# A change to a kernel

A Trainium2 kernel in raw Bass. Each change is traced through the code before it is run; then its result is given, and at the end why.

## The inputs

The reference program's inputs, by name, type and shape:

~~~text
L0_attn_x: float32 [16, 1024, 256]
L0_attn_q_w: float32 [256, 256]
L0_attn_q_b: float32 [256]
L0_attn_k_w: float32 [256, 256]
L0_attn_k_b: float32 [256]
L0_attn_v_w: float32 [256, 256]
L0_attn_v_b: float32 [256]
L0_attn_o_w: float32 [256, 256]
L0_attn_o_b: float32 [256]
L0_ffn_w_gate: float32 [704, 256]
L0_ffn_w_up: float32 [704, 256]
L0_ffn_w_down: float32 [256, 704]
L0_c: float32 [16, 256]
L0_wmod: float32 [256, 1536]
~~~

## The kernel

This version passes the check below. Parts that the changes do not touch are left out, as marked.

~~~python
import itertools
import math
from contextlib import ExitStack
import concourse.bass as bass
from concourse import mybir
ALU = mybir.AluOpType
ACT = mybir.ActivationFunctionType
AX = mybir.AxisListType
F32 = mybir.dt.float32
BF16 = mybir.dt.bfloat16
I32 = mybir.dt.int32
U32 = mybir.dt.uint32
P = 128
BANK = 512
B, S, D = 16, 1024, 256
H, HD = 16, 16
G = 4
NG = H // G
T = S // P
C = D // P
FF = 704
FH = FF // 2
GU = 2 * FF // P
FC = -(-FF // P)
BLOCK = 16
EPS = 1e-5
SPLIT = 6 * HD
KS = SPLIT + 6
KT = KS + 3
Q_PARTS = (0, 0, 0, 1, 1, 2)
K_PARTS = (0, 1, 2, 0, 1, 0)
VW = HD + 1
# ... lines 33 to 37 left out
PART_SLOT = (0, 1, 2, 0)
P_SLOTS = 3
NPAIR = T // 2
STEPS = [(kt, c) for c in range(2) for kt in range((c + 1) * T // 2)]
NS = len(STEPS)
TILES = [(0, 0, 4), (1, 0, 4), (2, 0, 2), (2, 2, 2), (3, 0, 2), (3, 2, 2)] + [(qt, h, 1) for qt in range(4, T) for h in range(G)]
NT = len(TILES)
FIRST, LAST = (0, T // 2), (T // 2 - 1, NS - 1)
DIAGONAL = [s for s, (kt, c) in enumerate(STEPS) if c == kt // (T // 2)]
def together(s):
    return max(1, BANK // span(s)[1]) if span(s)[1] in (P, 2 * P) else 1
def jobs_of(s):
    return G // together(s)
def tile_pitch(heads, w):
    return BANK if heads == 2 else w
# ... lines 53 to 56 left out
def cols(w):
    return max(0.42e-3 * w, 0.1)
class Plan:
    RINGS = {"A": ("PE", "ACT"), "D": ("PE", "DVE"), "Q": ("DVE", "POOL")}
    BANKS, AHEAD = 8, {"A": 4, "D": 3, "Q": 2}
    def __init__(self):
        self.jobs, self.order = {}, {e: [] for e in ("PE", "ACT", "DVE", "POOL", "SP")}
        self.bank, self.before, self.holder = {}, {}, {}
    def add(self, engine, event, cost, due, *after, lag=0.06, ring=None, takes=None, lock=None, banks=0, holder=None):
        self.jobs[engine, event] = (cost, due, [a for a in after if a], lag, ring, takes, lock, banks)
        if banks:
            self.holder[event] = holder or (self.RINGS[ring][1], event)
# ... lines 69 to 150 left out
def plan():
    p = Plan()
    L = 240.0
    def pe(event, cost, due, *after, ring, on, takes_cost, then=(), lock=None, banks=1):
        p.add("PE", event, cost, due, *after, lag=0.22, ring=ring, lock=lock, banks=banks)
        p.add(on, event, takes_cost, due, ("PE", event), *then, takes=ring)
    def projections(b, at):
# ... lines 158 to 171 stand in the diff
                due = at + (0.12 + 0.12 * u) * L
                pe(("U", b, u, hf), 1.75, due, ("ACT", ("TR", b, 0, hf)), ("ACT", ("TR", b, 1, hf)), last, ring="A", on="ACT",
                   takes_cost=0.7, then=(("POOL", ("SPL", b, u - 2)),) if u >= 2 else ())
                last = ("PE", ("U", b, u, hf))
            free = [("SP", ("MOVE", b, 0, g)) for g in (0, 1)] if u == 3 else \
                [("SP", ("MOVE", b - 1, (3, 1, 2)[u], g)) for g in ((2, 3), (0, 1), (2, 3))[u]]
            p.add("POOL", ("SPL", b, u), 6.5, due, ("ACT", ("U", b, u, 0)), ("ACT", ("U", b, u, 1)),
                  ("POOL", ("SPL", b, u - 1)) if u else ("POOL", ("SPL", b - 1, 3)), *free)
        for u, g in ((0, 0), (1, 0), (0, 1), (1, 1), (2, 2), (3, 2), (2, 3), (3, 3)):
            p.add("SP", ("MOVE", b, u, g), 3.9, at + (g + 1) * L / NG, ("POOL", ("SPL", b, u)),
# ... lines 182 to 196 stand in the diff
                   then=(("DVE", ("SM", b, g - 1) if g else ("SM", b - 1, NG - 1)),) if j == 0 else ())
                last = ("PE", ("S", b, g, j))
                n += heads * w
            old = ("MT", b, g - 1) if g else ("MT", b - 1, NG - 1)
            p.add("DVE", ("SM", b, g), 1.5, due, ("DVE", ("S", b, g, NT - 1)), ("DVE", old))
# ... lines 202 to 204 left out
    def attention(b, at):
        n, last = 0, ("PE", ("T", b - 1, NG - 1, NS - 1, jobs_of(NS - 1) - 1))
        for g in range(NG):
            for s in range(NS):
                w = span(s)[1]
                heads = together(s)
# ... lines 211 to 217 stand in the diff
                    last = ("PE", ("T", b, g, s, i))
# ... lines 219 to 225 stand in the diff
                    p.add("ACT", ("CO", b, g, c), 0.6, due, ("PE", ("PV", b, g, s)), ("SP", ("NUM", *past)), ("SP", ("DEN", *past)))
            normalise(b, g, due)
    def normalise(b, g, due):
        old = (b, g - 1) if g else (b - 1, NG - 1)
        done = [("ACT", ("CO", b, g, c)) for c in range(2)]
# ... lines 231 to 237 left out
    def weights():
        for n in range(GU // 2 + 1):
            p.add("DVE", ("WQ", 0, n), 5.1, 60.0 + 16.0 * n, ("DVE", ("WQ", 0, n - 1)), ring=None)
            pe(("WT", 0, n), 1.1, 66.0 + 16.0 * n, ("DVE", ("WQ", 0, n)), ("PE", ("WT", 0, n - 1)), ring="A", on="ACT", takes_cost=0.6)
        p.add("SP", ("DOWN", 0), 0.7, 120.0, ("PE", ("WT", 0, 3)), ("DVE", ("WQ", 0, GU // 2)), lag=5.0)
        for m in range(C):
            p.add("DVE", ("WQ", 0, GU // 2 + 1 + m), 6.3, 160.0 + 16.0 * m, ("SP", ("DOWN", 0)), ("DVE", ("WQ", 0, GU // 2 + m)))
# ... lines 245 to 256 stand in the diff
            p.add("SP", ("XIN", b, r), 0.7, at + L * (r + 2) / NPAIR, ("SP", ("OUT", b - 1, r)) if b else ("PE", ("WD", 0, C - 1, 1)), lag=3.0)
            p.add("POOL", ("FOLD", b, r), 1.3, at + L * (r + 2) / NPAIR, ("SP", ("XIN", b, r)), ("POOL", ("OB", b)),
                  ("POOL", ("FOLD", b, r - 1)) if r else None)
    def feed_forward(b, at):
# ... lines 261 to 274 stand in the diff
            pe(("XT", b, r), 0.55, due + 8, ("POOL", ("XQ", b, r)), ("PE", ("UP", *tile(2 * r - 3))),
               ring="A", on="ACT", takes_cost=0.59)
            for t in (2 * r, 2 * r + 1):
                late = due + 10 + 0.5 * every * (t % 2)
                for k in range(2):
                    pe(("GA", b, t, k), 1.2, due + 10 + k, ("ACT", ("XT", b, r)), ("PE", ("HT", *tile(2 * r - 1), 1)),
                       ("PE", ("GA", b, t, 0)) if k else (("PE", ("GA", b, t - 1, 1)) if t % 2 else None),
                       ring="A", on="ACT", takes_cost=1.8 if 2 * (t % 2) + k in (0, 3) else 0.5,
                       lock=((b, r), t % 2 == 1 and k == 1))
                pe(("UP", b, t), 2.4, late + 2, ("PE", ("GA", b, t, 1)), ("PE", ("UP", *tile(t - 1))), ring="D", on="DVE",
                   takes_cost=0.95, banks=2, then=(("ACT", ("GA", b, t, 1)),))
                p.add("DVE", ("HR", b, t), 1.75, late + 4, ("DVE", ("UP", b, t)), ("DVE", ("HQ", *tile(t - 1))))
                p.add("DVE", ("HQ", b, t), 3.15, late + 6, ("DVE", ("HR", b, t)), ring="Q")
                p.add("POOL", ("HQ", b, t), 3.4, late + 8, ("DVE", ("HQ", b, t)), takes="Q")
                for k in range(2):
                    pe(("HT", b, t, k), 0.55 if k == 0 else 0.3, late + 12, ("POOL", ("HQ", b, t)),
                       ("PE", ("HT", b, t, 0)) if k else None, ("PE", ("DN", *tile(t - 2))), ring="A", on="ACT",
                       takes_cost=0.59 if k == 0 else 0.38)
                pe(("DN", b, t), 2.75, late + 14, ("ACT", ("HT", b, t, 1)), ("PE", ("DN", *tile(t - 1))), ring="D", on="DVE",
                   takes_cost=0.47, then=(("POOL", ("RES", *tile(t - 2))),))
                p.add("POOL", ("RES", b, t), 0.8, late + 16, ("DVE", ("DN", b, t)), ("POOL", ("RES", *tile(t - 1))))
# ... lines 296 to 307 left out
NUMBER = {r: {e: n for n, e in enumerate(setup + PLAN.rings[r], 1)} for r, setup in (("A", SETUP_A), ("D", SETUP_D), ("Q", []))}
def adaln_block(nc, x, wq, bq, wk, bk, wv, bv, wo, bo, w_gu, w_down, cond, w_mod, out):
# ... lines 310 to 313 left out
    with ExitStack() as ctx:
        def sb(name, shape, dt=F32):
            return ctx.enter_context(nc.sbuf_tensor(name, shape, dt))
        def sem(name):
            return ctx.enter_context(nc.semaphore(name))
        banks = ctx.enter_context(nc.psum_tensor("banks", [P, Plan.BANKS * BANK], F32))
        qa = [sb(f"qa{g}", [P, G, S], BF16) for g in range(NG)]
        ka = [sb(f"ka{g}", [P, G, S], BF16) for g in range(NG)]
# ... lines 322 to 324 left out
        va = sb("va", [P, T, H, VW])
        xa = sb("xa", [P, T, D])
        xa_flat = xa[:, :, :].rearrange("p t f -> p (t f)")
        qk = [xa_flat[:, n * S:(n + 1) * S] for n in range(2)]
        xr = sb("xr", [P, T, D])
# ... lines 330 to 336 left out
        cb_row, sb_row, gb_row = (ffn_rows[:, n, :] for n in range(3))
        obg = sb("obg", [P, D])
        xb = [sb(f"xb{n}", [P, 2 * D]) for n in range(2)]
        xqT = [sb(f"xqT{n}", [P, C, 2 * P]) for n in range(2)]
        hid = [sb(f"hid{n}", [P, FC * P]) for n in range(2)]
        tm = [sb(f"tm{n}", [P, FF]) for n in range(2)]
        hqT = [sb(f"hqT{n}", [P, FC, P]) for n in range(2)]
        delta = [sb(f"delta{n}", [P, D]) for n in range(2)]
        wqT, wkT, wvT, woT, wog = (sb(n, [P, C, D]) for n in ("wqT", "wkT", "wvT", "woT", "wog"))
# ... lines 346 to 358 stand in the diff
        top_parts = sb("top_parts", [P, 3, G * T], BF16)
        topT = [sb(f"topT{n}", [3 * G * T, P], BF16) for n in range(2)]
        amax, inv = ({k: sb(n + k, [P, w // BLOCK]) for k, w in (("X", 2 * D), ("H", FF))} for n in ("amax", "inv"))
        scales = {k: [sb(f"scale{k}{n}", [P, w // BLOCK]) for n in range(2)] for k, w in (("X", 2 * D), ("H", FF))}
        tiniest = sb("tiniest", [P, FF // BLOCK])
# ... lines 364 to 375 left out
        pos_b = arena[:, 10 * D:14 * D]
        ones = arena[:, 14 * D:18 * D]
        a_full, a_free = sem("a_full"), sem("a_free")
        d_full, d_free = sem("d_full"), sem("d_free")
        pv_done = sem("pv_done")
# ... lines 381 to 391 stand in the diff
        top_ready = sem("top_ready")
        top_in = [sem(f"top_in{g}") for g in range(NG)]
        rounded, gridded, quant_done = (sem(n) for n in ("rounded", "gridded", "quant_done"))
        x2_done = sem("x2_done")
        vector_step = sem("vector_step")
        w_in = [sem(f"w_in{n}") for n in range(5)]
        pool_set, mask_set, ident_set, tiny_set, slope_in, cs_ready = (
            sem(n) for n in ("pool_set", "mask_set", "ident_set", "tiny_set", "slope_in", "cs_ready"))
        banks_clear, pad_clear, rows_out = sem("banks_clear"), sem("pad_clear"), sem("rows_out")
        ones_set, pos_ready, key_rows = sem("ones_set"), sem("pos_ready"), sem("key_rows")
        norm_ready, mod_ready, static_rows, wq_ready = (sem(n) for n in ("norm_ready", "mod_ready", "static_rows", "wq_ready"))
# ... lines 403 to 405 left out
        def bank(event):
            first, number = PLAN.bank[event]
            return banks[:, first * BANK:(first + number) * BANK]
        in_a, in_d, in_q = NUMBER["A"], NUMBER["D"], NUMBER["Q"]
        block = ctx.enter_context(nc.Block())
        @block.sync
        def _(sp):
            sp.dma_start(c_sb[:, :], cond).then_inc(w_in[0], 16)
            sp.dma_start(w_mod_sb, w_mod[0:P, :]).then_inc(w_in[0], 16)
            sp.dma_start(w_mod_sb2, w_mod[P:2 * P, :]).then_inc(w_in[0], 16)
            sp.dma_start(xa[:, :, :], x[0].rearrange("(t p) f -> p t f", p=P)).then_inc(x_in, 16)
            for dst, src in ((wqT, wq), (wkT, wk)):
                sp.dma_start(dst[:, :, :], src.rearrange("(c p) n -> p c n", p=P)).then_inc(w_in[2], 16)
            for dst, src in ((bqc, bq), (bkc, bk)):
                sp.dma_start(dst[:, :], src).then_inc(w_in[2], 16)
            sp.wait_ge(tiny_set, 1)
            sp.dma_start(slope_col[SPLIT:KS, :], slope_row[0:1, 0:6, :]).then_inc(slope_in, 16)
            sp.dma_start(is_a[SPLIT:KS, :], slope_row[0:1, 6, 0:6]).then_inc(slope_in, 16)
# ... lines 424 to 431 stand in the diff
                         w_gu[8 * P:GU * P, :].rearrange("(n p) k -> p n k", p=P)).then_inc(w_in[1], 16)
            sp.wait_ge(mod_ready, 1)
            for n, src in enumerate((2, 4, 3, 5)):
                sp.dma_start(rows_dram[:, n * D:(n + 1) * D], mod[:, src, :]).then_inc(rows_out, 16)
            sp.wait_ge(rows_out, 64)
            def batch_tiles(a, b, r):
                return a[b].rearrange("(t p) f -> p t f", p=P)[:, 2 * r:2 * r + 2, :]
            for e in PLAN.order["SP"]:
                kind, b = e[0], e[1]
                if kind == "GROW":
                    if b:
                        sp.wait_ge(wog_ready, b)
                    sp.dma_start(ga_row[:, :], rows_dram[b:b + 1, 0:D].broadcast_to((P, D))).then_inc(ga_in, 16)
                elif kind == "FROW":
                    if b:
                        sp.wait_ge(x2_done, b * T)
# ... lines 448 to 519 left out
        def _(pe):
# ... lines 521 to 526 left out
            def open_banks(e, a=(), d=()):
                for sem, number, setup, read in ((a_free, in_a, SETUP_A, a), (d_free, in_d, SETUP_D, d)):
                    before = [number.get(o, 0) if o else len(setup) for o in PLAN.before[e]]
                    done = max(before + [number[r] for r in read])
                    if done:
                        pe.wait_ge(sem, done)
                copied = [(o[1] * NG + o[2]) * 2 + o[3] + 1 for o in PLAN.before[e] if o and o[0] == "CO"]
                if copied:
                    pe.wait_ge(o_free, max(copied))
                return bank(e)
            def setup():
# ... lines 538 to 546 left out
                for n in range(3):
                    ps = open_setup(("MM", n))
                    for c, w in enumerate((w_mod_sb, w_mod_sb2)):
                        mm = pe.matmul(ps[0:B, 0:BANK], csT[:, c, :], w[:, n * BANK:(n + 1) * BANK], start=(c == 0), stop=(c == C - 1))
# ... lines 551 to 553 left out
                for k in range(2 * C):
                    src = mod[:, 1 - k // C, (k % C) * P:(k % C + 1) * P]
                    mm = pe.transpose(ps[:, k * B:(k + 1) * B], src, ident[0:B, 0:B])
                mm.then_inc(a_full, 1)
            def run():
                for e in PLAN.order["PE"]:
                    kind, b = e[0], e[1]
                    if kind == "T":
# ... lines 562 to 564 left out
                        heads = together(s)
                        ps = open_banks(e)
                        if s == 0 and j == 0:
                            pe.wait_ge(top_in[g], b * 16 + 16)
                        if heads == G:
                            pe.matmul(ps[:, :], identb[:, :], maskT[:, :].unsqueeze(1).broadcast_to((P, G, P)),
                                      start=True, stop=False, skip_group_check=True)
# ... lines 572 to 581 stand in the diff
                        kt, c = STEPS[s]
                        q0, w = span(s)
                        if s in FIRST:
# ... lines 585 to 591 stand in the diff
                                           probs[:, s % P_SLOTS, h, 0:w], start=s in FIRST,
                                           stop=s in LAST, skip_group_check=True)
                        mm.then_inc(pv_done, 1)
                    elif kind == "S":
                        _, _, g, j = e
                        qt, h0, heads = TILES[j]
                        w = (qt + 1) * P
                        ps = open_banks(e)
                        if j == 0:
                            for u in (2 * (g // 2), 2 * (g // 2) + 1):
                                pe.wait_ge(part_in[u, g], b * 96 + 96)
                            if b == 0:
                                pe.wait_ge(static_rows, G * g + G)
                                pe.wait_ge(key_rows, g + 1)
                        triangle = mask[:, S - P:S]
# ... lines 607 to 622 stand in the diff
                        pe.wait_ge(top_ready, b * NG + e[2] + 1)
                        pe.transpose(ps[0:3 * G * T, 0:P // 2].bitcast(BF16),
                                     top_parts[:, :, :].rearrange("p a n -> p (a n)"), identb[:, :]).then_inc(d_full, 1)
                    elif kind == "TR":
                        _, _, c, hf = e
                        ps = open_banks(e)
                        pe.wait_ge(xn_ready, b * 2 + hf + 1)
                        for t in range(4):
                            mm = pe.transpose(ps[:, t * P:(t + 1) * P], xa[:, 4 * hf + t, c * P:(c + 1) * P], ident[:, :])
                        mm.then_inc(a_full, 1)
                    elif kind == "U":
                        _, _, u, hf = e
# ... lines 635 to 637 left out
                        for c in range(C):
                            mm = pe.matmul(ps[:, :], w[:, c, m * P:(m + 1) * P], featT[:, c, hf * BANK:(hf + 1) * BANK],
                                           start=(c == 0), stop=(c == C - 1))
                        mm.then_inc(a_full, 1)
                    elif kind == "WT":
# ... lines 643 to 646 left out
                        for c in range(C):
                            for j in range(tiles):
                                a = 2 * n + j
                                src = wraw[:, a * D:(a + 1) * D] if a < 8 else wraw2[:, (a - 8) * D:(a - 7) * D]
                                mm = pe.transpose(ps[:, (c * tiles + j) * P:(c * tiles + j + 1) * P],
                                                  src[:, c * P:(c + 1) * P], ident[:, :])
                        mm.then_inc(a_full, 1)
                    elif kind == "WD":
                        _, _, m, k = e
                        ps = open_banks(e)
                        pe.wait_ge(wq_ready, GU // 2 + 2 + m)
                        for j in range(4 if k == 0 else FC - 4):
                            a = m * FF + (4 * k + j) * P
                            z = min(a + P, (m + 1) * FF)
                            mm = pe.transpose(ps[0:z - a, j * P:(j + 1) * P], wraw[:, a:z], ident[:, :])
                        mm.then_inc(a_full, 1)
                    elif kind == "V":
                        half = e[2]
                        if b == 0:
                            pe.wait_ge(w_in[4], 16 * 4)
                        ps = open_banks(e, a=[("TR", b, c, half) for c in range(C)])
                        for t in range(4):
# ... lines 669 to 674 stand in the diff
                        ps = open_banks(e)
                        if r == 0:
                            pe.wait_ge(normal, b * C + C)
                            pe.wait_ge(wog_ready, b + 1)
                        for j in range(2):
                            t = 2 * r + j
                            for c in range(C):
                                mm = pe.matmul(ps[:, j * D:(j + 1) * D], onT[:, c, t * P:(t + 1) * P], wog[:, c, :],
                                               start=(c == 0), stop=(c == C - 1))
                        mm.then_inc(d_full, 1)
                    elif kind == "XT":
# ... lines 686 to 688 left out
                        for c in range(C):
                            for j in range(2):
                                k = 2 * c + j
                                mm = pe.transpose(ps[:, k * P:(k + 1) * P], xb[r % 2][:, j * D + c * P:j * D + (c + 1) * P],
                                                  ident[:, :])
                        mm.then_inc(a_full, 1)
                    elif kind in ("GA", "UP"):
                        t = e[2]
                        src = xqT[(t // 2) % 2][:, :, (t % 2) * P:(t % 2 + 1) * P]
# ... lines 698 to 729 left out
        def _(act):
# ... lines 731 to 739 left out
            def run():
                for e in PLAN.order["ACT"]:
                    kind, b = e[0], e[1]
                    if kind == "CO":
                        _, _, g, c = e
                        n = b * NG + g
                        act.wait_ge(pv_done, n * NS + LAST[c] + 1)
# ... lines 747 to 749 left out
                        nc.scalar.copy(oT[:, c * BANK:(c + 1) * BANK], bank(("PV", b, g, FIRST[c]))).then_inc(o_free, 1)
                        continue
                    if kind == "KROW":
                        g = e[2]
                        act.wait_ge(pos_ready, 1)
                        act.wait_ge(ones_set, g + 1)
# ... lines 756 to 764 stand in the diff
                        if (b, g, s, j) == (0, 0, 0, 0):
                            act.wait_ge(rows_out, 64)
                            act.wait_ge(static_rows, H)
                        if j == 0 and (b * NG + g) * NS + s >= P_SLOTS:
                            act.wait_ge(pv_done, (b * NG + g) * NS + (s - P_SLOTS + 1))
                        act.wait_ge(a_full, full)
                        nc.scalar.activation(probs[:, s % P_SLOTS, j * heads:(j + 1) * heads, 0:w],
                                             ps[:, 0:heads * w].rearrange("p (h q) -> p h q", h=heads), ACT.Exp).then_inc(a_free, 1)
                    elif kind == "TR":
                        _, _, c, hf = e
                        act.wait_ge(a_full, full)
                        nc.scalar.activation(featT[:, c, hf * BANK:(hf + 1) * BANK], ps[:, :], ACT.Identity,
                                             bias=modc[:, C + c, b:b + 1], scale=modc[:, c, b:b + 1]).then_inc(a_free, 1)
                    elif kind == "U":
                        _, _, u, hf = e
# ... lines 780 to 783 left out
                        bias, factor = (bqc, 1.0 / math.sqrt(HD)) if name == "q" else (bkc, 1.0)
                        nc.scalar.activation(qk[u % 2][:, hf * BANK:(hf + 1) * BANK], ps[:, :], ACT.Identity,
                                             bias=bias[:, m:m + 1], scale=factor).then_inc(a_free, 1)
# ... lines 787 to 820 left out
        def _(pool):
# ... lines 822 to 850 left out
            def split(b, u):
                dst = parts[PART_SLOT[u]]
# ... lines 853 to 859 left out
                pool.wait_ge(a_free, max(in_a["U", b, u, hf] for hf in range(2)))
                done = b * 4 + u + 1
                nc.gpsimd.tensor_scalar(dst[:, 0, :], qk[u % 2], 1.0, 1.0, ALU.mult, ALU.mult).then_inc(high_done, 1)
                pool.wait_ge(high_done, done)
                nc.gpsimd.tensor_tensor(qk[u % 2], qk[u % 2], dst[:, 0, :], ALU.subtract).then_inc(rest_done, 1)
                pool.wait_ge(rest_done, done)
                nc.gpsimd.tensor_scalar(dst[:, 1, :], qk[u % 2], 1.0, 1.0, ALU.mult, ALU.mult).then_inc(mid_done, 1)
                pool.wait_ge(mid_done, done)
                nc.gpsimd.tensor_tensor(dst[:, 2, :], qk[u % 2], dst[:, 1, :], ALU.subtract).then_inc(split_done, 1)
            def run():
                for e in PLAN.order["POOL"]:
                    kind, b = e[0], e[1]
                    if kind == "SPL":
                        split(b, e[2])
                    elif kind == "OB":
                        pool.wait_ge(ga_in, b * 16 + 16)
# ... lines 876 to 882 stand in the diff
                            pool.wait_ge(d_full, in_d["O", b - 1, NPAIR - 1])
                        nc.gpsimd.tensor_tensor(wog[:, :, :], woT[:, :, :],
                                                ga_row[:, :].unsqueeze(1).broadcast_to((P, C, D)), ALU.mult).then_inc(wog_ready, 1)
                    elif kind == "FOLD":
                        t = 2 * e[2]
                        pool.wait_ge(obg_ready, b + 1)
                        pool.wait_ge(xr_in[e[2]], b * 16 + 16)
                        nc.gpsimd.tensor_tensor(xr[:, t:t + 2, :], xr[:, t:t + 2, :],
                                                obg[:, :].unsqueeze(1).broadcast_to((P, 2, D)), ALU.add).then_inc(folded, 1)
# ... lines 892 to 909 left out
                    elif kind == "RES":
                        t = e[2]
                        pool.wait_ge(d_free, in_d["DN", b, t])
                        nc.gpsimd.tensor_tensor(xr[:, t, :], xr[:, t, :], delta[t % 2][:, :], ALU.add).then_inc(x2_done, 1)
            run()
        @block.vector
        def _(dve):
            steps = itertools.count(1)
            def step(ins):
                ins.then_inc(vector_step, 1)
                dve.wait_ge(vector_step, next(steps))
            def rsqrt(k):
                var, y = mv[k][:, :, 1], rs[k][:, :]
                v, a = ve[:, :], tn[:, :]
                step(nc.vector.tensor_scalar(v, var, EPS, None, ALU.add))
                step(nc.vector.tensor_scalar(y.bitcast(I32), v.bitcast(I32), -0.5, RSQRT_GUESS, ALU.mult, ALU.add))
                for _ in range(3):
# ... lines 927 to 932 stand in the diff
                step(ins)
                for t in range(t0, t0 + n):
                    ins = nc.vector.bn_aggr(mv[k][:, t, :], stats[:, t, :])
                step(ins)
            def normal_rows(tiles):
                for t in tiles:
                    ins = nc.vector.tensor_scalar(xa[:, t, :], xa[:, t, :], mv[0][:, t, 0:1], rs[0][:, t:t + 1],
                                                  ALU.subtract, ALU.mult)
                ins.then_inc(xn_ready, 1)
# ... lines 942 to 961 left out
            def run():
                for e in PLAN.order["DVE"]:
# ... lines 964 to 987 left out
                    elif kind == "MT":
# ... lines 989 to 993 left out
                        dve.wait_ge(d_full, in_d[e])
                        nc.vector.tensor_copy(topT[g % 2][:, :],
                                              bank(e)[0:3 * G * T, 0:P // 2].bitcast(BF16)).then_inc(d_free, 1)
# ... lines 997 to 1000 left out
                            dve.wait_ge(rsums_out, 16 * n)
                        nc.vector.reciprocal(rsums[:, :], sums[:, :]).then_inc(rsums_ready, 1)
                    elif kind == "N1":
                        dve.wait_ge(x_in, b * 16 + 16)
# ... lines 1005 to 1012 stand in the diff
                            nc.vector.tensor_scalar(qa[g][SPLIT:KS, i, :], ones[SPLIT:KS, :],
                                                    slope_col[SPLIT:KS, g * G + i:g * G + i + 1], None, ALU.mult).then_inc(static_rows, 1)
                    elif kind == "WQ":
                        n = e[2]
                        if n <= GU // 2:
                            dve.wait_ge(w_in[1], 32)
                            w = 2 * D if 2 * n + 1 < GU else D
                            tile = wraw[:, 2 * n * D:2 * n * D + w] if n < 4 else wraw2[:, (2 * n - 8) * D:(2 * n - 8) * D + w]
                        else:
                            dve.wait_ge(w_in[3], 16)
                            m, w = n - GU // 2 - 1, FF
# ... lines 1024 to 1044 stand in the diff
                        dve.wait_ge(folded, b * NPAIR + r + 1)
                        dve.wait_ge(d_full, in_d[e])
                        nc.vector.tensor_tensor(tile, bank(e)[:, 0:2 * D].rearrange("p (t f) -> p t f", t=2), tile,
                                                ALU.add).then_inc(d_free, 1)
                        dve.wait_ge(d_free, in_d[e])
                        moments(1, xr, 2 * r, 2)
                    elif kind == "LR":
                        rsqrt(1)
                    elif kind == "LN":
                        r = e[2]
# ... lines 1055 to 1072 stand in the diff
                            dve.wait_ge(d_free, in_d["UP", b, e[2]])
                        block_scales(xb[e[2] % 2][:, :] if k == "X" else hid[e[2] % 2][:, 0:FF],
                                     amax[k][:, :], scales[k][e[2] % 2][:, :], inv[k][:, :])
                    elif kind in ("XQ", "HQ"):
                        done = in_q[e]
# ... lines 1078 to 1081 left out
                    elif kind == "UP":
                        t = e[2]
                        dve.wait_ge(a_free, in_a["GA", b, t, 1])
                        dve.wait_ge(d_full, in_d[e])
                        halves = lambda ap, w: ap.rearrange("p (k n) -> p k n", n=w)[:, :, 0:FH]
                        h1 = halves(hid[t % 2][:, 0:FF], FH)
                        nc.vector.tensor_tensor(h1, h1, halves(bank(e), BANK), ALU.mult).then_inc(d_free, 1)
# ... lines 1089 to 1149 left out
def kernel(**inputs):
# ... lines 1151 to 1153 left out
    def turned(w):
        return np.ascontiguousarray(w.T)
    def by_dim(a):
        return np.ascontiguousarray(a.reshape(a.shape[:-1] + (NG, G, HD)).swapaxes(-1, -2).reshape(a.shape))
    def column(v):
        return np.ascontiguousarray(v.reshape(C, P).T)
    i = {k[3:]: np.asarray(v) for k, v in inputs.items()}
    arrays = {
# ... lines 1162 to 1168 stand in the diff
    }
    arrays = {f"in_{k}": np.ascontiguousarray(v) for k, v in arrays.items()}
    nc = bacc.Bacc("TRN2", target_bir_lowering=False, num_devices=1, dynamic_dma_scratch_size=1024)
    args = [nc.dram_tensor(k, v.shape, mybir.dt.from_np(v.dtype), kind="ExternalInput").ap() for k, v in arrays.items()]
    args.append(nc.dram_tensor("out_x", (B, S, D), F32, kind="ExternalOutput").ap())
# ... lines 1174 to 1176 left out
~~~

## The check

Each version is built for the chip and then run in the instruction-level simulator with its race detector on. The run must end, and the outputs must be finite and agree with the reference within bounds. A version can fail by a data race, a semaphore race, a deadlock, NaN or inf, wrong values, a read of memory that it has not written, or a refusal by the build. The simulator fills memory that was never written with NaN and refuses most reads of bytes that still belong to an earlier tile.

## Change 1, to the kernel above

~~~diff
--- before.py
+++ after.py
@@ -158,14 +158,14 @@
         if b:
             p.add("SP", ("XA", b), 0.7, at, ("POOL", ("SPL", b - 1, 3)), lag=7.0)
             for h in range(2):
-                p.add("DVE", ("N1", b, h), 2.4, at + 0.05 * L, ("SP", ("XA", b)), ("DVE", ("N3", b - 1, 1)),
+                p.add("DVE", ("N1", b, h), 2.4, at + 0.05 * L, ("SP", ("XA", b)),
                       ("DVE", ("N1", b, 0)) if h else None)
             p.add("DVE", ("N2", b), 2.2, at + 0.06 * L, ("DVE", ("N1", b, 1)))
             for h in range(2):
-                p.add("DVE", ("N3", b, h), 1.75, at + 0.07 * L + h, ("DVE", ("N2", b)), ("DVE", ("N3", b, 0)) if h else None)
+                p.add("ACT", ("N3", b, h), 1.6, at + 0.07 * L + h, ("DVE", ("N2", b)), ("ACT", ("N3", b, 0)) if h else None)
         for c in range(C):
             for hf in range(2):
-                pe(("TR", b, c, hf), 0.5, at + 0.08 * L + c, ("DVE", ("N3", b, 1)), ("PE", ("V", b - 1, 1)), ring="A", on="ACT", takes_cost=0.8)
+                pe(("TR", b, c, hf), 0.5, at + 0.08 * L + c, ("ACT", ("N3", b, 1)), ("PE", ("V", b - 1, 1)), ring="A", on="ACT", takes_cost=0.8)
         last = None
         for u in range(4):
             for hf in range(2):
@@ -182,15 +182,15 @@
                   ("PE", ("T", b - 1, g, NS - 1, jobs_of(NS - 1) - 1)), ("SP", ("TOP", b - 1, g + 1)) if g + 1 < NG else None, lag=6.0)
         for v in range(2):
             pe(("V", b, v), 3.5, at + L, ("ACT", ("TR", b, 0, 1)), ("ACT", ("TR", b, 1, 1)),
-               ("ACT", ("T", b - 1, NG - 1, NS - 1, jobs_of(NS - 1) - 1)), ("PE", ("V", b, 0)) if v else None, ring="D", on="DVE",
-               takes_cost=1.75, banks=2, then=(("PE", ("PV", b - 1, NG - 1, NS - 1)),))
+               ("ACT", ("T", b - 1, NG - 1, NS - 1, jobs_of(NS - 1) - 1)), ("PE", ("V", b, 0)) if v else None, ring="A", on="ACT",
+               takes_cost=1.05, banks=2, then=(("PE", ("PV", b - 1, NG - 1, NS - 1)),))
     def maxima(b, at):
         n, last = 0, ("PE", ("S", b - 1, NG - 1, NT - 1))
         for g in range(NG):
             for j, (qt, _, heads) in enumerate(TILES):
                 w = (qt + 1) * P
                 due = at + L * n / (NG * sum(h * (q + 1) * P for q, _, h in TILES)) - 30.0
-                pe(("S", b, g, j), 0.65 if qt == 0 else heads * (cols(w) + 0.11) if w <= BANK else cols(BANK) + cols(w - BANK), due, last,
+                pe(("S", b, g, j), 0.65 if qt == 0 else heads * cols(w) + 0.11 * (2 if qt == 1 else heads) if w <= BANK else cols(BANK) + cols(w - BANK), due, last,
                    *([("SP", ("MOVE", b, u, g)) for u in (2 * (g // 2), 2 * (g // 2) + 1)]
                      + [("DVE", ("QROW", b, g)), ("ACT", ("KROW", b, g))] if j == 0 else ()),
                    ring="D", on="DVE", takes_cost=(0.2 if w <= BANK else 0.33) + 1.042e-3 * w * heads, banks=-(-heads * tile_pitch(heads, w) // BANK),
@@ -211,7 +211,7 @@
                 for i in range(jobs_of(s)):
                     due = at + L * n / (NG * NS * G)
                     old = b * NG * NS + n // G - P_SLOTS
-                    pe(("T", b, g, s, i), 0.63 if heads == G else heads * (cols(w) + (0.1 if s in DIAGONAL else 0.0)) + 0.01, due, last,
+                    pe(("T", b, g, s, i), 0.63 if heads == G else heads * cols(w) + (0.11 if s in DIAGONAL else 0.01), due, last,
                        ("SP", ("TOP", b, g)) if (s, i) == (0, 0) else None, ring="A", on="ACT",
                        takes_cost=0.17 + 0.833e-3 * w * heads,
                        then=(("PE", ("PV", old // (NG * NS), old // NS % NG, old % NS)),) if i == 0 else ())
@@ -219,7 +219,7 @@
                     n += heads
                 c = STEPS[s][1]
                 p.add("PE", ("PV", b, g, s), 1.9e-3 * w + 0.03, due + 3, ("ACT", ("T", b, g, s, jobs_of(s) - 1)),
-                      ("PE", ("PV", b, g, s - 1)) if s else None, ("DVE", ("V", b, 1)) if (g, s) == (0, 0) else None, lag=0.22,
+                      ("PE", ("PV", b, g, s - 1)) if s else None, ("ACT", ("V", b, 1)) if (g, s) == (0, 0) else None, lag=0.22,
                       banks=1 if s in FIRST else 0, holder=("ACT", ("CO", b, g, c)) if s in FIRST else None)
                 if s in LAST:
                     past = (b, g - 1) if g else (b - 1, NG - 1)
@@ -245,12 +245,14 @@
             for k in range(2):
                 pe(("WD", 0, m, k), 0.8, 166.0 + 16.0 * m, ("DVE", ("WQ", 0, GU // 2 + 1 + m)), ("PE", ("WD", 0, m, 0)) if k else ("PE", ("WD", 0, m - 1, 1)),
                    ring="A", on="ACT", takes_cost=0.6)
+        p.add("DVE", ("BB", 0), 0.4, 30.0)
+        pe(("BO", 0), 0.95, 40.0, ("DVE", ("BB", 0)), ring="D", on="DVE", takes_cost=0.45)
         for g in range(NG):
             p.add("DVE", ("QROW", 0, g), 2.8, -30.0 + 20.0 * g, ("DVE", ("QROW", 0, g - 1)))
             p.add("ACT", ("KROW", 0, g), 3.6, -30.0 + 20.0 * g, ("ACT", ("KROW", 0, g - 1)))
     def residual(b, at):
         p.add("SP", ("GROW", b), 0.7, at, ("POOL", ("WG", b - 1)), lag=3.0)
-        p.add("POOL", ("OB", b), 0.75, at + 10.0, ("SP", ("GROW", b)), ("POOL", ("FOLD", b - 1, NPAIR - 1)))
+        p.add("POOL", ("OB", b), 0.75, at + 10.0, ("SP", ("GROW", b)), ("POOL", ("FOLD", b - 1, NPAIR - 1)), ("DVE", ("BO", 0)))
         p.add("POOL", ("WG", b), 1.3, at + 12.0, ("POOL", ("OB", b)), ("PE", ("O", b - 1, NPAIR - 1)))
         p.add("SP", ("FROW", b), 0.7, at + L, ("POOL", ("RES", b - 1, T - 1)), lag=3.0)
         for r in range(NPAIR):
@@ -261,14 +263,15 @@
         for r in range(NPAIR):
             pe(("O", b, r), 1.75, at + 2.0 + r, ("POOL", ("MUL", b, 0)), ("POOL", ("MUL", b, 1)), ("POOL", ("WG", b)),
                ring="D", on="DVE", takes_cost=2.0, then=(("POOL", ("FOLD", b, r)), ("DVE", ("LN", b - 1, NPAIR - 1))))
-        p.add("DVE", ("LR", b), 2.4, at + 6.0, *(("DVE", ("O", b, r)) for r in range(NPAIR)))
+        p.add("DVE", ("LR", b), 2.5, at + 6.0, *(("DVE", ("O", b, r)) for r in range(NPAIR)))
         first, every = at + 0.06 * L, 0.235 * L
         for r in range(NPAIR):
             due = first + r * every
             pair = lambda n: (b, r + n) if r + n >= 0 else (b - 1, r + n + NPAIR)
             tile = lambda t: (b, t) if t >= 0 else (b - 1, t + T)
-            p.add("DVE", ("LN", b, r), 2.6, due, ("DVE", ("LR", b)), ("ACT", ("WT", 0, GU // 2)), ("ACT", ("WD", 0, C - 1, 1)), ("SP", ("FROW", b)), ("PE", ("XT", *pair(-2))),
+            p.add("ACT", ("LX", b, r), 0.8, due - 2, ("DVE", ("LR", b)), ("ACT", ("WT", 0, GU // 2)), ("ACT", ("WD", 0, C - 1, 1)), ("PE", ("XT", *pair(-2))),
                   ("DVE", ("HQ", *tile(2 * r - 3))))
+            p.add("DVE", ("LN", b, r), 1.4, due, ("ACT", ("LX", b, r)), ("SP", ("FROW", b)))
             p.add("DVE", ("XR", b, r), 1.35, due + 2, ("DVE", ("LN", b, r)), ("DVE", ("XQ", *pair(-1))))
             p.add("DVE", ("XQ", b, r), 2.75, due + 4, ("DVE", ("XR", b, r)), ring="Q")
             p.add("POOL", ("XQ", b, r), 2.6, due + 6, ("DVE", ("XQ", b, r)), takes="Q")
@@ -346,13 +349,13 @@
         wguT = sb("wguT", [P, C, 2 * FF])
         wdT = sb("wdT", [P, FC, D])
         bqc, bkc = sb("bqc", [P, C]), sb("bkc", [P, C])
-        bv_row, bo_row = sb("bv_row", [P, D]), sb("bo_row", [P, D])
+        bvc, bo_row = sb("bvc", [P, C]), sb("bo_row", [P, D])
         modc = sb("modc", [P, 2 * C, B])
         mask = sb("mask", [P, S], BF16)
         maskT = sb("maskT", [P, P], BF16)
         ident, identb = sb("ident", [P, P]), sb("identb", [P, P], BF16)
         stats = sb("stats", [P, T, 6])
-        mv, rs = ([sb(f"{n}{k}", shape) for k in range(2)] for n, shape in (("mv", [P, T, 2]), ("rs", [P, T])))
+        mv, rs, ms = ([sb(f"{n}{k}", shape) for k in range(2)] for n, shape in (("mv", [P, T, 2]), ("rs", [P, T]), ("ms", [P, T])))
         ve, tn = sb("ve", [P, T]), sb("tn", [P, T])
         top = sb("top", [P, G * T])
         top_rest = sb("top_rest", [P, G * T])
@@ -381,11 +384,11 @@
         o_free = sem("o_free")
         sums_in, rsums_ready, rsums_out, rsumT_in = sem("sums_in"), sem("rsums_ready"), sem("rsums_out"), sem("rsumT_in")
         outputs_in, normal = sem("outputs_in"), sem("normal")
-        va_ready = sem("va_ready")
         x_in, ga_in, ffn_rows_in = sem("x_in"), sem("ga_in"), sem("ffn_rows_in")
         xr_in = [sem(f"xr_in{r}") for r in range(NPAIR)]
         stored = [sem(f"stored{r}") for r in range(NPAIR)]
-        xn_ready = sem("xn_ready")
+        xn_ready, bv_ready = sem("xn_ready"), sem("bv_ready")
+        row_scales, rows_scaled = [sem(f"row_scales{k}") for k in range(2)], sem("rows_scaled")
         obg_ready, wog_ready, folded = sem("obg_ready"), sem("wog_ready"), sem("folded")
         high_done, rest_done, mid_done, split_done = (sem(n) for n in ("high_done", "rest_done", "mid_done", "split_done"))
         part_in = {(u, g): sem(f"part_in_{u}_{g}") for u in range(4) for g in (2 * (u // 2), 2 * (u // 2) + 1)}
@@ -424,8 +427,8 @@
             sp.dma_start(is_b[SPLIT:KS, :], slope_row[0:1, 7, 0:6]).then_inc(slope_in, 16)
             for dst, src in ((wvT, wv), (woT, wo)):
                 sp.dma_start(dst[:, :, :], src.rearrange("(c p) n -> p c n", p=P)).then_inc(w_in[4], 16)
-            for dst, src in ((bv_row, bv), (bo_row, bo)):
-                sp.dma_start(dst[:, :], src.broadcast_to((P, D))).then_inc(w_in[4], 16)
+            sp.dma_start(bvc[:, :], bv).then_inc(w_in[4], 16)
+            sp.dma_start(bo_row[:, :], bo.broadcast_to((P, D))).then_inc(w_in[4], 16)
             sp.dma_start(wraw[:, 0:8 * D].rearrange("p (n k) -> p n k", k=D),
                          w_gu[0:8 * P, :].rearrange("(n p) k -> p n k", p=P)).then_inc(w_in[1], 16)
             sp.dma_start(wraw2[:, 0:3 * D].rearrange("p (n k) -> p n k", k=D),
@@ -572,10 +575,11 @@
                         for m in range(heads):
                             h = j * heads + m
                             mm = pe.matmul(ps[:, m * w:(m + 1) * w], ka[g][0:KT, h, kt * P:(kt + 1) * P], qa[g][0:KT, h, q0:q0 + w],
-                                           start=heads < G, stop=heads == G or s not in DIAGONAL, skip_group_check=True)
-                            if s in DIAGONAL and heads < G:
-                                mm = pe.matmul(ps[:, m * w:m * w + P], identb[:, :], maskT[:, :], start=False, stop=True,
-                                               skip_group_check=True)
+                                           start=heads < G and m == 0, stop=heads == G or s not in DIAGONAL, skip_group_check=True)
+                        if s in DIAGONAL and heads < G:
+                            mm = pe.matmul(ps[:, 0:heads * w].rearrange("p (h q) -> p h q", h=heads)[:, :, 0:P], identb[:, :],
+                                           maskT[:, :].unsqueeze(1).broadcast_to((P, heads, P)), start=False, stop=True,
+                                           skip_group_check=True)
                         mm.then_inc(a_full, 1)
                     elif kind == "PV":
                         _, _, g, s = e
@@ -585,7 +589,7 @@
                             open_banks(e)
                         out = bank(("PV", b, g, FIRST[c]))[:, q0 - c * BANK:q0 - c * BANK + w]
                         if g == 0 and s == 0:
-                            pe.wait_ge(va_ready, b + 1)
+                            pe.wait_ge(a_free, in_a["V", b, 1])
                         pe.wait_ge(a_free, in_a["T", b, g, s, jobs_of(s) - 1])
                         for h in range(G):
                             mm = pe.matmul(out[32 * h:32 * h + VW, :], va[:, kt, g * G + h, :],
@@ -607,16 +611,19 @@
                         if qt == 0:
                             pe.matmul(ps[:, :], identb[:, :], triangle.unsqueeze(1).broadcast_to((P, G, P)),
                                       start=True, stop=False, skip_group_check=True)
+                        paired = 2 if qt == 1 else 1
                         for m in range(heads):
                             for a in range(0, w, BANK):
                                 z = min(w, a + BANK)
                                 at = m * tile_pitch(heads, w) + a
                                 mm = pe.matmul(ps[:, at:at + z - a], qa[g][0:KS, h0 + m, qt * P:(qt + 1) * P],
-                                               ka[g][0:KS, h0 + m, a:z], start=qt > 0, stop=qt == 0 or heads == 1,
+                                               ka[g][0:KS, h0 + m, a:z], start=qt > 0 and m % paired == 0,
+                                               stop=qt == 0 or heads == 1, skip_group_check=True)
+                            if heads > 1 and qt > 0 and m % paired == paired - 1:
+                                at = (m + 1 - paired) * tile_pitch(heads, w)
+                                mm = pe.matmul(ps[:, at:at + paired * w].rearrange("p (h k) -> p h k", h=paired)[:, :, w - P:w], identb[:, :],
+                                               triangle.unsqueeze(1).broadcast_to((P, paired, P)), start=False, stop=True,
                                                skip_group_check=True)
-                            if heads > 1 and qt > 0:
-                                at = m * tile_pitch(heads, w) + w - P
-                                mm = pe.matmul(ps[:, at:at + P], identb[:, :], triangle, start=False, stop=True, skip_group_check=True)
                         mm.then_inc(d_full, 1)
                     elif kind == "MT":
                         ps = open_banks(e)
@@ -669,6 +676,12 @@
                             for c in range(C):
                                 mm = pe.matmul(ps[:, t * D:(t + 1) * D], featT[:, c, (4 * half + t) * P:(4 * half + t + 1) * P],
                                                wvT[:, c, :], start=(c == 0), stop=(c == C - 1))
+                        mm.then_inc(d_full, 1)
+                    elif kind == "BO":
+                        ps = open_banks(e)
+                        pe.wait_ge(bv_ready, 1)
+                        for c in range(C):
+                            mm = pe.matmul(ps[:, 0:D], delta[0][:, c * P:(c + 1) * P], woT[:, c, :], start=(c == 0), stop=(c == C - 1))
                         mm.then_inc(d_full, 1)
                     elif kind == "O":
                         r = e[2]
@@ -756,9 +769,33 @@
                         nc.scalar.copy(ka[g][SPLIT:KS, :, :],
                                        pos_a[SPLIT:KS, :].unsqueeze(1).broadcast_to((6, G, S))).then_inc(key_rows, 1)
                         continue
+                    if kind == "N3":
+                        act.wait_ge(row_scales[0], b + 1)
+                        for t in range(4 * e[2], 4 * e[2] + 4):
+                            ins = nc.scalar.activation(xa[:, t, :], xa[:, t, :], ACT.Identity, bias=ms[0][:, t:t + 1],
+                                                       scale=rs[0][:, t:t + 1])
+                        ins.then_inc(xn_ready, 1)
+                        continue
+                    if kind == "LX":
+                        r = e[2]
+                        act.wait_ge(row_scales[1], b + 1)
+                        if b or r >= 2:
+                            act.wait_ge(a_full, in_a["XT", b, r - 2] if r >= 2 else in_a["XT", b - 1, r + 2])
+                        for j in range(2):
+                            t = 2 * r + j
+                            ins = nc.scalar.activation(xb[r % 2][:, j * D:(j + 1) * D], xr[:, t, :], ACT.Identity,
+                                                       bias=ms[1][:, t:t + 1], scale=rs[1][:, t:t + 1])
+                        ins.then_inc(rows_scaled, 1)
+                        continue
                     ps = bank(e)
                     full = in_a[e]
-                    if kind == "T":
+                    if kind == "V":
+                        t = 4 * e[2]
+                        if b:
+                            act.wait_ge(pv_done, b * NG * NS)
+                        act.wait_ge(a_full, full)
+                        nc.scalar.copy(va[:, t:t + 4, :, 0:HD], ps.rearrange("p (t h w) -> p t h w", t=4, h=H)).then_inc(a_free, 1)
+                    elif kind == "T":
                         _, _, g, s, j = e
                         _, w = span(s)
                         heads = together(s)
@@ -876,7 +913,7 @@
                         if b:
                             pool.wait_ge(folded, b * NPAIR)
                         else:
-                            pool.wait_ge(w_in[4], 16 * 4)
+                            pool.wait_ge(d_free, in_d["BO", 0])
                         nc.gpsimd.tensor_tensor(obg[:, :], bo_row[:, :], ga_row[:, :], ALU.mult).then_inc(obg_ready, 1)
                     elif kind == "WG":
                         if b:
@@ -927,6 +964,8 @@
                     step(nc.vector.tensor_tensor(a, y, y, ALU.mult))
                     step(nc.vector.scalar_tensor_tensor(out=a, in0=a, scalar=-0.5, in1=v, op0=ALU.mult, op1=ALU.mult))
                     step(nc.vector.scalar_tensor_tensor(out=y, in0=a, scalar=1.5, in1=y, op0=ALU.add, op1=ALU.mult))
+                nc.vector.scalar_tensor_tensor(out=ms[k][:, :], in0=mv[k][:, :, 0], scalar=-1.0, in1=y,
+                                               op0=ALU.mult, op1=ALU.mult).then_inc(row_scales[k], 1)
             def moments(k, src, t0, n):
                 for t in range(t0, t0 + n):
                     ins = nc.vector.bn_stats(stats[:, t, :], src[:, t, :])
@@ -1005,8 +1044,6 @@
                         moments(0, xa, 4 * e[2], 4)
                     elif kind == "N2":
                         rsqrt(0)
-                    elif kind == "N3":
-                        normal_rows(range(4 * e[2], 4 * e[2] + 4))
                     elif kind == "QROW":
                         g = e[2]
                         for i in range(G):
@@ -1024,21 +1061,13 @@
                             tile = wraw[:, m * FF:(m + 1) * FF]
                         quantise(tile, w).then_inc(wq_ready, 1)
                         dve.wait_ge(wq_ready, n + 1)
-                    elif kind == "V":
-                        t = 4 * e[2]
-                        if b:
-                            dve.wait_ge(pv_done, b * NG * NS)
-                        else:
-                            dve.wait_ge(w_in[4], 16 * 4)
+                    elif kind == "BB":
+                        dve.wait_ge(w_in[4], 16 * 4)
+                        nc.vector.tensor_copy(delta[0][:, :].rearrange("p (c n) -> p c n", c=C),
+                                              bvc[:, :].unsqueeze(2).broadcast_to((P, C, P))).then_inc(bv_ready, 1)
+                    elif kind == "BO":
                         dve.wait_ge(d_full, in_d[e])
-                        ps = bank(e).rearrange("p (t h w) -> p t h w", t=4, h=H)
-                        for j in range(4):
-                            ins = nc.vector.tensor_tensor(va[:, t + j, :, 0:HD], ps[:, j, :, :],
-                                                          bv_row[:, :].rearrange("p (h w) -> p h w", h=H), ALU.add)
-                        ins.then_inc(d_free, 1)
-                        if e[2] == 1:
-                            dve.wait_ge(d_free, in_d[e])
-                            dve.sem_inc(va_ready, 1)
+                        nc.vector.tensor_tensor(bo_row[:, :], bo_row[:, :], bank(e)[:, 0:D], ALU.add).then_inc(d_free, 1)
                     elif kind == "O":
                         r = e[2]
                         tile = xr[:, 2 * r:2 * r + 2, :]
@@ -1055,18 +1084,9 @@
                         h2 = xb[r % 2][:, :].rearrange("p (t f) -> p t f", t=2)
                         if r == 0:
                             dve.wait_ge(ffn_rows_in, b * 16 + 16)
-                        if b or r >= 2:
-                            dve.wait_ge(a_full, in_a["XT", b, r - 2] if r >= 2 else in_a["XT", b - 1, r + 2])
-                        for j in range(2):
-                            ins = nc.vector.scalar_tensor_tensor(out=h2[:, j, :], in0=xr[:, 2 * r + j, :],
-                                                                 scalar=mv[1][:, 2 * r + j, 0:1],
-                                                                 in1=cb_row, op0=ALU.subtract, op1=ALU.mult)
-                        step(ins)
-                        for j in range(2):
-                            ins = nc.vector.scalar_tensor_tensor(out=h2[:, j, :], in0=h2[:, j, :],
-                                                                 scalar=rs[1][:, 2 * r + j:2 * r + j + 1],
-                                                                 in1=sb_row, op0=ALU.mult, op1=ALU.add)
-                        step(ins)
+                        dve.wait_ge(rows_scaled, b * NPAIR + r + 1)
+                        step(nc.vector.tensor_tensor(h2, h2, cb_row.unsqueeze(1).broadcast_to((P, 2, D)), ALU.mult))
+                        step(nc.vector.tensor_tensor(h2, h2, sb_row.unsqueeze(1).broadcast_to((P, 2, D)), ALU.add))
                     elif kind in ("XR", "HR"):
                         k = kind[0]
                         if kind == "HR":
@@ -1162,7 +1182,7 @@
         "x": i["attn_x"],
         "wq": by_dim(turned(i["attn_q_w"])), "bq": column(by_dim(i["attn_q_b"])),
         "wk": by_dim(turned(i["attn_k_w"])), "bk": column(by_dim(i["attn_k_b"])),
-        "wv": turned(i["attn_v_w"]), "bv": i["attn_v_b"].reshape(1, D),
+        "wv": turned(i["attn_v_w"]), "bv": column(i["attn_v_b"]),
         "wo": turned(i["attn_o_w"]), "bo": i["attn_o_b"].reshape(1, D),
         "w_gu": np.concatenate([i["ffn_w_gate"], i["ffn_w_up"]]), "w_down": i["ffn_w_down"],
         "cond": i["c"], "w_mod": i["wmod"],
~~~

### Trace

1. The diff, in order.
- The plan moves N3 from DVE to ACT and TR follows it. V moves from ring D/DVE to ring A/ACT, and the S and T costs change. PV now depends on ACT's V. BB, BO and LX events are added, and LN depends on LX.
- Allocation: `bv_row` becomes `bvc` [P, C], and `ms` [P, T] twice is added. Semaphore `va_ready` goes; `bv_ready`, `row_scales` and `rows_scaled` come.
- SP loads `bvc` plainly and `bo_row` by broadcast.
- PE: T and S masks become one matmul over several heads, with `start` only on the first head of a bank. PV waits `a_free`. The V branch gains a `d_full` increment line, and a BO branch follows it.
- ACT: N3, LX and V branches. POOL: OB waits for BO.
- DVE: `rsqrt` writes `ms`; N3 and V branches go; BB and BO come; LN is rewritten.
- Host: `bv` goes through `column`.

2. T masks. With heads 2 and w = 256 the pair fills 512 columns, one bank. Head 0 has `start=True` and clears the bank's bits. Head 1 has `start=False`, finds its columns' bits clear and overwrites. Then the mask matmul has `start=False` and adds on both heads' first 128 columns, whose bits are set. The Trainium skill's PSUM page gives this as a working idiom for groups on disjoint columns. With heads 1, m = 0 always starts. This closes.

3. S masks. For qt = 1, w = 256 and four heads, the pitch is w = 256, so heads 0,1 lie in one bank and 2,3 in the next. `start=qt > 0 and m % paired == 0` starts at m = 0 and m = 2, one per bank. The mask comes at m = 1 over `at` = 0 to 512, columns 128:256 of each, and at m = 3 over 512 to 1024. For qt = 2 and 3, two heads with pitch 512 give `paired` = 1, so each bank starts alone; for qt = 2 the mask covers 256:384 of 384. For qt >= 4 with heads 1, each 512 chunk starts and no mask matmul follows, as before. The arithmetic holds.

4. BO. BB waits `w_in[4]` for 64: wvT, woT, bvc and bo_row, four DMAs, so all have landed. It writes `delta[0]` as [P, 2, 128], each column chunk a broadcast of `bvc[:, c]`, and increments `bv_ready`. PE waits 1, then contracts partitions: every output row becomes bv times woT. woT's landing reaches PE through `bv_ready`. DVE then adds this to `bo_row`, and OB waits `d_free` at `in_d["BO", 0]`. Softmax rows sum to one after normalisation, so adding bv through wo is the same as adding it to v. `column(bv)` gives element c*128+p at [p, c], matching woT's layout. Later writes of `delta[0]` are by DN on DVE, behind DVE's BO, which waited for PE's read. This closes.

5. `ms` and `rs`. Each `step` waits for completion, so y is finished when `ms` = -mean*y is formed; its increment of `row_scales[k]` is what ACT waits for with b + 1. ACT's N3 computes x*rs + ms = (x - mean)*rs. Bias and scale are [P, 1] pointers, which ACTIVATE accepts. Rewriting `rs[0]` in N2 of the next batch follows a reload of `xa`, planned behind the pool split, which waits for ACT's U, which follows N3 in ACT's order. For `rs[1]`, DVE's LN waits `rows_scaled` for b*4 + r + 1 before the next LR. Values of LN: ((x - mean)*rs)*cb + sb, the same product.

6. LX overwrites `xb[r % 2]`. For r = 2 it waits `a_full` at `in_a["XT", b, 0]`, the reader two pairs back; for b > 0, r = 0 it waits for pair 2 of b - 1. The wait has moved from DVE to ACT whole. It is sound provided `a_full` counts every ring-A event up to that number.

7. So is `a_full` incremented once per ring-A event? V is now `ring="A", on="ACT"`, so it gets a number in `in_a` and none in `in_d`. ACT's V branch reads `full = in_a[e]`, then `act.wait_ge(a_full, full)`, and ends `.then_inc(a_free, 1)`. The PE side after the change reads:
`wvT[:, c, :], start=(c == 0), stop=(c == C - 1))` then `mm.then_inc(d_full, 1)` then `elif kind == "BO":`.
The old `mm.then_inc(d_full, 1)` now closes BO. V's own increment is thus still on `d_full`, not on `a_full`. No printed line turns it into `a_full`.

8. Following ring D. Let the last ring-D event before V(0,0) on PE have number k. After it `d_full` is k; V(0,0) makes it k + 1 and V(0,1) k + 2. The next ring-D event, an S tile of number k + 1, is awaited on DVE by a wait for `in_d[e]` = k + 1. V's increment already meets that. DVE may read the S bank before or while PE writes it, with nothing ordering the two. That is a TensorE write against a VectorE read of one bank, which the PSUM page says collides when simultaneous. DVE's `d_free` then comes early, so PE's reuse waits are early as well. By batch 15 the surplus is 32.

9. Following ring A. With V(0,0) numbered n, `a_full` after it is n - 1. ACT blocks on n until a later ring-A matmul increments. V(0,1) does not; a T job or a transpose may. The T after both V's is short by two, so ACT can take T number m only when PE has issued number m + 2. Four T jobs make step 0 (jobs of width 512 are taken singly), and `pe.wait_ge(a_free, in_a["T", b, g, s, jobs_of(s) - 1])` in PV then needs two more ring-A events ahead of it in PE's order. `AHEAD` for A is 4, and the shortfall grows by 2 each batch, so it must outgrow the lookahead: the run stops eventually, perhaps already in batch 0 if PE's next bank waits for V's `a_free`.

10. Which is met first? The exact PE order and the bank assignment come from lines left out. From the due times, S tiles of later groups run beside the attention of earlier ones, so ring-D events continue after V(0,0); the first such event already has an unordered read. The stall can come from a bank owed by V or from PV's position with little lookahead, among other `a_free` waits of PE, and may come batches later. If PE stalls at once, no S write follows and the hang would be first.

11. Rest, briefly. ACT's V writes `va[:, t:t+4, :, 0:HD]` from a PSUM view of [P, 4, 16, 16], legal for ScalarE, and waits `pv_done` at b*NG*NS so old readers are done. PV waits `a_free` at `in_a["V", b, 1]`, covering both halves. The removed `va_ready` has no printed user left.

12. Weighing: the masks, bias folding and normalisation close. V's completion signal sits on the wrong semaphore, which certainly breaks the protocol. The forecast is that DVE's next ring-D read after V(0,0) is unordered with the PE matmul that fills that bank, reported as a data race; second comes a deadlock of ACT and PE over the short `a_full`.

Verdict before the run: it fails with a data race (chance of passing: 3 in 100).

### Result

The version failed with a data race.

~~~text
PsumBankConflict: PSUM bank conflict (core 0): DVE READ(banks) and the earlier PE WRITE(banks) both use PSUM bank 6, partitions 0-31, and nothing orders them: the earlier instruction is PE instruction #83 and engine DVE is only synchronized with PE instructions through #54.
Prior Instruction I-2667 :  PE Matmult out=[dt.float32@banks_set+3456:[[4096, 128], [1, 128]]] in=[dt.bfloat16@ka0_set+3072:[[4096, 102], [1, 128]], dt.bfloat16@qa0_set+3072:[[4096, 102], [1, 128]]] start_tensor_calc=False stop_tensor_calc=True tile_size=(128, 128) tile_position=(0, 0)  update:S[d_full]++1
Current Instruction I-35405 : DVE TensorReduce wait:S[d_full]>=5 out=[dt.float32@top_set:[[32, 128], [8, 4]]] in=[dt.float32@banks_set+3072:[[4096, 128], [128, 4], [1, 128]]] op=AluOpType.max axis=AxisListType.X  update:S[d_free]++1
~~~

## Trying a fix

Step 7 found it: V is in ring A but increments `d_full`. As step 8 foresaw, DVE's `d_full` wait for 5 is met early, at PE #54, before #83 writes its S tile in bank 6. V must signal `a_full`, which ACT awaits.

~~~diff
--- before.py
+++ after.py
@@ -677,5 +677,5 @@
                                 mm = pe.matmul(ps[:, t * D:(t + 1) * D], featT[:, c, (4 * half + t) * P:(4 * half + t + 1) * P],
                                                wvT[:, c, :], start=(c == 0), stop=(c == C - 1))
-                        mm.then_inc(d_full, 1)
+                        mm.then_inc(a_full, 1)
                     elif kind == "BO":
                         ps = open_banks(e)
~~~

Each V half now raises `a_full` once, so ACT's wait for `in_a[e]` matches and ring D counts only its own events. BO keeps its `d_full`. No semaphore or space is added. The remaining risk is a second fault hidden so far: in the moved N3 and LX, in the order of the ones column of `va` now that `va_ready` is gone, or in the new plan's lookahead. The printed waits for these close, so a pass is likely. Chance of passing: 87 in 100.

The patched version passed the check.

The run confirms that V's signal was the fault and that nothing behind it fails the check; the patched version was not run on a chip. The patch cures the fault, adds no further order and gives up no part of the change. The forecast's "The printed waits for these close" guessed at left-out lines, since the writer of the ones column of `va` is not printed.

## Why change 1 failed

A wait for an event's number must not be met before that event's own increment of the ring's semaphore; the rule comes from the code, where `NUMBER` counts a ring's events and each engine waits for those counts. Before the change V stood in ring D, so its `d_full` increment had a number in `in_d`. On a chip DVE may take maxima of an unfilled bank, and the Trainium skill's PSUM page says simultaneous access to one bank and quadrant raises `PSUM_COLLISION` and mostly gives readers wrong data.

The trace in hindsight. Steps 7 and 8 decided it and hold: step 7 set V's `in_a` number against its increment, and step 8 carried it to the early DVE read. The recount agrees: two V per batch over 16 batches gives 32.

Step 10 rested on left-out plan lines and guessed from due times that ring-D tiles follow V. The result settles that a race is reported, and places it in the first group, since the operands are `ka0` and `qa0`. Step 9's stall through a short `a_full` was never shown by a run; the patched version lacks its cause, because V now increments `a_full`.

To carry over. When an event moves from one counted ring to another, check the producer's increment as well as the consumer's wait and the number table. An increment left on the old semaphore releases the old ring's readers early where it can come before an increment that they count on, and it leaves the new ring's count short.
